# A change to a kernel

A Trainium2 kernel in raw Bass. Each change is traced through the code before it is run; then its result is given, and at the end why.

## The inputs

From the reference program:

~~~python
kernel_name = 'mk_macaron_d1_jaxref_r8_55cd96'
~~~

The reference program's inputs, by name, type and shape:

~~~text
L0_attn_x: float32 [8, 512, 128]
L0_attn_w_qkv: float32 [3072, 128]
L0_attn_w_fproj: float32 [64, 32]
L0_attn_b_fproj: float32 [64]
L0_attn_w_out: float32 [128, 1024]
L0_attn_b_out: float32 [128]
L0_ffn_gate_w: float32 [8, 128]
L0_ffn_we_gate: float32 [8, 128, 128]
L0_ffn_we_up: float32 [8, 128, 128]
L0_ffn_we_down: float32 [8, 128, 128]
L0_ffn_ws_gate: float32 [256, 128]
L0_ffn_ws_up: float32 [256, 128]
L0_ffn_ws_down: float32 [128, 256]
~~~

## The kernel

This version passes the check below. Parts that the changes do not touch are left out, as marked.

~~~python
from contextlib import ExitStack
import concourse.bass as bass
from concourse import mybir
F32 = mybir.dt.float32
F32R = mybir.dt.float32r
BF16 = mybir.dt.bfloat16
I32 = mybir.dt.int32
ALU = mybir.AluOpType
ACT = mybir.ActivationFunctionType
AX = mybir.AxisListType
P = 128
B, T, D = 8, 512, 128
TT = T // P
HEADS, DH = 16, 64
# ... lines 15 to 19 left out
CAPACITY = -(-5 * B * T * TOPK // (4 * E))
EPS = 1e-5
QSCALE = DH ** -0.5
QK = 2
# ... lines 24 to 30 left out
CHUNKS = B // CB
# ... lines 32 to 48 left out
def ffn_units():
    shared, routed = range(NSH), range(NSH, GROUPS)
    first = [(b, g) for gs in (shared, routed) for b in range(CB) for g in gs]
    return first + [(b, g) for b in range(CB, B) for g in range(GROUPS)]
# ... lines 53 to 67 left out
def macaron(nc, x, w_gate_up, w_down, gate_t, w_qk, w_v, w_out, b_out, fproj, bproj,
            rope, fourier, consts, consts_b, codes, rows, out):
    with ExitStack() as ctx:
# ... lines 71 to 74 left out
        x_tok = sb("x_tok", [P, B, TT, D])
# ... lines 76 to 80 left out
        qk_hi = sb("qk_hi", [P, PAIRS, QK, P], F32R)
        qk_lo = sb("qk_lo", [P, PAIRS, QK, P], F32R)
# ... lines 83 to 86 left out
        rope_t = sb("rope_t", [P, 2, T])
        fenc = sb("fenc", [P, T])
# ... lines 89 to 92 left out
        x2_hi = sb("x2_hi", [P, 2, T], F32R)
        x2_lo = sb("x2_lo", [P, 2, T], F32R)
# ... lines 95 to 107 left out
        pt = work[:, 4096:].rearrange("p (g k n) -> p g k n", g=2, k=TT)
        st_qk = work[:, 0:PAIRS * QK * P].rearrange("p (a b n) -> p a b n", a=PAIRS, b=QK)
        st_v = work[:, 2048:2048 + INNER]
        st_gu = work[:, 3072:3072 + 2 * GROUPS * P]
        share = [work[:, first:first + E * T].rearrange("p (h t e n) -> p h t e n", h=2, t=TT, e=HALF_E)
                 for first in (8192, 4096)]
        o_t = sb("o_t", [P, 2, T])
        rec_all = sb("rec_all", [P, 2, T])
# ... lines 116 to 120 left out
        comb_w = sb("comb_w", [P, B * TT, E])
        comb_rows = sb("comb_rows", [P, P])[0:CT * E, :]
        qk_h = sb("qk_h", [P, SETS, QK, T], F32R)
        qk_l = sb("qk_l", [P, SETS, QK, T], F32R)
        turn = sb("turn", [P, 2, QK, T])
        side = sb("side", [P, QK, T])
        side_turned = sb("side_turned", [P, QK, T])
# ... lines 128 to 133 left out
        shift = sb("shift", [P, 2, T], F32R)
        ones_r = sb("ones_r", [P, P], F32R)
        ones_f = sb("ones_f", [P, DH])
        o_raw = sb("o_raw", [P, 3, T])
        den_rows = sb("den_rows", [P, T])
        den_c = sb("den_c", [P, 2, 2, 2])
        rec_c = sb("rec_c", [P, 2, 2, 2, 2])
        den_d = nc.dram_tensor("den_d", (B * PAIRS, 4, T // 2), F32).ap()
        rec_d = nc.dram_tensor("rec_d", (B * PAIRS, 2, T), F32).ap()
        fourier_s, fproj_s = turn[0:NF, 0, 0, :], turn[0:NF, 0, 1, 0:P]
        alone_later = [work[:, 6 * T:7 * T], work[:, 7 * T:8 * T], o_raw[:, 0], o_raw[:, 1]]
        alone_first = [work[:, n * T:(n + 1) * T] for n in range(6)] + [turn[:, 1, 0], turn[:, 1, 1]] + alone_later[2:]
        joined_later = [o_raw[:, 0], o_raw[:, 1], turn[:, 1, 0], turn[:, 1, 1]]
        joined_first = [work[:, n * T:(n + 1) * T] for n in range(8)] + joined_later[2:]
# ... lines 148 to 150 left out
        banks = ctx.enter_context(nc.psum_tensor("banks", [P, 8, T], F32))
        bank = [banks[:, i, :] for i in range(8)]
# ... lines 153 to 160 left out
        def setup_sync(sp):
# ... lines 162 to 172 left out
            for b in range(CB, B):
                sp.dma_start(x_tok[:, b], x[b].rearrange("(t p) d -> p t d", p=P)).then_inc(in_x, 16)
            sp.dma_start(wo[:].rearrange("p g d -> p (g d)"), w_out).then_inc(in_att, 16)
            sp.dma_start(rope_t[:].rearrange("p a t -> p (a t)"), rope).then_inc(in_att, 16)
            sp.dma_start(bo[:], b_out).then_inc(in_att, 16)
            sp.dma_start(own_rows[:], rows).then_inc(in_att, 16)
        def attention_weights(sp):
            sp.dma_start(work[:, 0:PAIRS * QK * P], w_qk).then_inc(in_att, 16)
            sp.dma_start(st_v, w_v).then_inc(in_att, 16)
        def setup_act(act):
            act.wait_ge(in_first, 32)
            act.wait_ge(consts_ready, 5)
            for n in range(2 * CB):
                first = n // 2 * 2 * E
                ins = nc.scalar.activation(gate_hl[:, n, first:first + E], gate_w[:], ACT.Copy)
# ... lines 188 to 195 left out
        def gate_up_high(act, n):
            act.wait_ge(in_ffn, 16)
            nc.scalar.activation(gate_up_part(gu_hi[:].rearrange("p g n -> p (g n)"), n), gate_up_part(st_gu, n),
                                 ACT.Copy).then_inc(w_hi_ready, 1)
        def setup_dve(dve):
# ... lines 201 to 203 left out
            nc.vector.memset(ones_f[:], 1.0).then_inc(consts_ready, 1)
# ... lines 205 to 216 left out
        def fourier_terms(pe, to):
            pe.wait_ge(in_fourier, 48)
            nc.tensor.matmul(to, fproj_s, fourier_s, start=True, stop=True).then_inc(fenc_ps, 1)
        def norm_small(steps, n, tiles):
# ... lines 221 to 227 left out
            elif n == 2:
                steps.mark(nc.vector.tensor_scalar(mean[:], mv[:, :, 0], 0.5, None, ALU.mult))
                steps.mark(nc.vector.tensor_scalar(rs[:], ve[:], 1.0 / D, EPS, ALU.mult, ALU.add))
                steps.mark(nc.vector.tensor_tensor(nt[:, 0, :], mv[:, :, 1], mv[:, :, 1], ALU.mult))
            elif n == 3:
                steps.mark(nc.vector.scalar_tensor_tensor(ve[:], nt[:, 0, :], 0.25, rs[:], ALU.mult, ALU.add))
            elif n == 4:
                steps.mark(nc.vector.tensor_scalar(rsi[:], ve[:].bitcast(I32), 1, None, ALU.logical_shift_right))
            elif n == 5:
                steps.mark(nc.vector.tensor_scalar(rs[:].bitcast(I32), rsi[:], -1, RSQRT_MAGIC, ALU.mult, ALU.add))
            elif n % 3 == 0:
                steps.mark(nc.vector.tensor_tensor(nt[:, 0, :], ve[:], rs[:], ALU.mult))
                steps.mark(nc.vector.tensor_scalar(nt[:, 2, :], rs[:], -0.5, None, ALU.mult))
            elif n % 3 == 1:
                steps.mark(nc.vector.tensor_tensor(nt[:, 1, :], nt[:, 0, :], rs[:], ALU.mult))
            else:
                steps.mark(nc.vector.scalar_tensor_tensor(rs[:], nt[:, 1, :], -3.0, nt[:, 2, :],
                                                          ALU.add, ALU.mult))
        def norm_stage(steps, n, xb):
# ... lines 247 to 252 left out
            else:
                steps.wait()
                for t in range(TT):
                    last = nc.vector.tensor_scalar(xn[:, t, :], xb(t), mean[:, t:t + 1], rs[:, t:t + 1],
                                                   ALU.subtract, ALU.mult)
# ... lines 258 to 264 left out
        def ffn(tag, last, share_d, follow=None):
# ... lines 266 to 270 left out
            G, U, Y = (bank[0], bank[1]), (bank[2], bank[3]), (bank[4], bank[5])
            XT, LP = bank[6], bank[7]
            y_f, log_t = rec_all[:, 0, :], side[:, 0] if last else rec_all[:, 1, :]
            act_g = turn[:, 0] if last else o_t
# ... lines 275 to 281 left out
            def logits_bank(c):
                return (bank[4], LP)[c] if last and c < 2 else XT
            def small_bank(c):
                return bank[5] if last and c == 0 else LP
# ... lines 286 to 291 left out
            def at_least(eng, sem_, n):
                if n > 0:
                    eng.wait_ge(sem_, n)
# ... lines 295 to 303 left out
            def turned_at(i):
                return next((b for b in range(B) if DOWN_AT[last_of(b)] + 1 == i), None)
            def hid(i):
                return hid_first[i % len(hid_first)] if i < WINDOW else hid_later[i % len(hid_later)]
            def used_by(i):
                return max((n for n in range(i) if hid(n) is hid(i)), default=-1)
            def front_ps(b):
                if last and b < 2 * CB:
                    return (bank[4], bank[5], LP, LP)[b]
                return bank[5] if b == 1 else XT
# ... lines 314 to 322 left out
            def pe(pe, ahead=None):
                def front(b):
                    if last and b == CB:
                        pe.wait_ge(att["den_copied"], att["ys"])
# ... lines 327 to 350 left out
                def positions(c):
                    pe.wait_ge(s["masks"], c + 1)
                    to = pos_ps(c)
                    nc.tensor.matmul(to.rearrange("p (t e) -> p t e", e=E), ones_b[:],
                                     count_b[:].unsqueeze(1).broadcast_to([P, CT, E]), start=True, stop=False)
                    for t in range(CT - 1):
                        nc.tensor.matmul(to[:, (t + 1) * E:].rearrange("p (t e) -> p t e", e=E), ones_b[:],
                                         mask_b[:, t:t + 1, :].broadcast_to([P, CT - 1 - t, E]),
                                         start=False, stop=False)
                    ins = nc.tensor.matmul(to, before_b[:], mask_b[:].rearrange("p t e -> p (t e)"),
# ... lines 361 to 366 left out
                def gate_up(i):
# ... lines 368 to 371 left out
                    for dst, j, read, done in ((G[i % 2], g, "silu", "gate_ps"), (U[i % 2], GROUPS + g, "gated", "up_ps")):
# ... lines 373 to 375 left out
                        ins.then_inc(s[done], 1)
# ... lines 377 to 400 left out
                def period(i):
# ... lines 402 to 404 left out
                    if turned_at(i) is not None:
                        transpose_y(turned_at(i))
                    if batch_at(i, FRONT_AT) is not None:
# ... lines 408 to 435 left out
                elif ahead == "turn":
# ... lines 437 to 452 left out
            def fronts_before(b):
                return CB + sum(1 for i in range(DOWN_AT[last_of(b)] + 1) if batch_at(i, FRONT_AT) is not None)
            def logits_before(b):
                return 1 + sum(1 for i in range(DOWN_AT[last_of(b)] + 1) if chunk(i)[0] < CHUNKS and chunk(i)[1] == LOGITS_AT)
            def turns_before(b):
                at = next((i for i in range(N) if batch_at(i, FRONT_AT) == b), -1)
                return sum(1 for i in range(at + 1) if turned_at(i) is not None)
            def act(act, ahead=None):
                def tokens(b):
                    c = b // CB
                    if last and b == 0:
                        act.wait_ge(att["xt_ps"], B)
# ... lines 465 to 478 left out
                def x_high(b):
                    act.wait_ge(s["xt_ps"], b + 1)
                    nc.scalar.activation(xh(b), front_ps(b)[:], ACT.Copy).then_inc(s["x_hi_ready"], 1)
                def copy_logits(c):
                    act.wait_ge(s["logits_t"], c + 1)
                    at_least(act, s["logits"], c)
                    nc.scalar.activation(log_t[0:GATE_ROWS], logits_bank(c)[0:GATE_ROWS], ACT.Copy).then_inc(s["logits_copied"], 1)
# ... lines 486 to 488 left out
                def copy_shares(c):
# ... lines 490 to 492 left out
                    nc.scalar.activation(comb_rows, rows_ps(c), ACT.Copy).then_inc(s["rows_ready"], 1)
# ... lines 494 to 497 left out
                def copy_y(b):
                    act.wait_ge(s["down"], last_of(b) + 1)
                    at_least(act, s["yt_ps"], b)
                    nc.scalar.activation(y_f, Y[b % 2][:], ACT.Copy, scale=0.5).then_inc(s["y_copied"], 1)
                def period(i):
# ... lines 503 to 507 left out
                    if batch_at(i, FRONT_AT) is not None:
                        x_high(batch_at(i, FRONT_AT))
                    if batch_at(i, TOKENS_AT) is not None:
# ... lines 511 to 521 left out
                    if turned_at(i + 1) is not None:
# ... lines 523 to 548 left out
            def dve(dve, ahead=None):
                tt, ts, stt = nc.vector.tensor_tensor, nc.vector.tensor_scalar, nc.vector.scalar_tensor_tensor
                reduce = nc.vector.tensor_reduce
                per_e = lambda ap: ap.unsqueeze(2).broadcast_to([P, CT, E])
                per_tile = lambda ap: ap.unsqueeze(1).broadcast_to([P, CT, E])
# ... lines 554 to 556 left out
                def norm(n, c):
# ... lines 558 to 562 left out
                    else:
                        steps.wait()
                        stt(shift_c[:], mean_c[:], -1.0, rs_c[:], ALU.mult, ALU.mult).then_inc(s["normed"], 1)
                def route(n, c):
# ... lines 567 to 586 left out
                    elif n == 6:
                        routed.mark(tt(probs, exps, per_e(rest), ALU.mult))
# ... lines 589 to 592 left out
                    elif n in (9, 15):
                        routed.mark(tt(equal, equal, per_tile(code[:]), ALU.mult))
# ... lines 595 to 598 left out
                    elif n == 12:
                        routed.mark(stt(others, chosen[:, 0], -4.0, probs, ALU.mult, ALU.add))
# ... lines 601 to 603 left out
                    elif n == 19:
                        dve.wait_ge(s["masks"], c + 1)
                        routed.mark(tt(others, probs, mask_b[:], ALU.mult))
# ... lines 607 to 610 left out
                    elif n == 21:
                        routed.mark(tt(others, others, per_e(first), ALU.mult))
                    elif n == 22:
                        dve.wait_ge(s["pos"], c + 1)
                        routed.mark(tt(count[:], count[:], tile_n[:], ALU.add))
                        stt(comb_w[:, now, :], before_it, float(CAPACITY), others, ALU.is_lt, ALU.mult)\
# ... lines 617 to 622 left out
                def gated(i):
# ... lines 624 to 626 left out
                    tt(hid(i), act_g[:, i % 2, :], U[i % 2][:], ALU.mult).then_inc(s["gated"], 1)
                def first_tokens():
                    dve.wait_ge(s["normed"], 1)
                    for t in range(TT):
                        n = TT + t
                        ins = ts(xn2[1][:, t, :], x_tok[:, 1, t, :], rs_c[:, n:n + 1], shift_c[:, n:n + 1], ALU.mult, ALU.add)
# ... lines 633 to 637 left out
                def period(i):
# ... lines 639 to 643 left out
                    if turned_at(i) is not None:
# ... lines 645 to 647 left out
                    if batch_at(i, FRONT_AT) is not None:
# ... lines 649 to 680 left out
                if not last:
# ... lines 682 to 688 left out
                    dve.wait_ge(in_x, 16 * (B - CB))
# ... lines 690 to 694 left out
            def pool(pool):
                def weighted(i):
# ... lines 697 to 701 left out
                    nc.gpsimd.tensor_tensor(tiled, tiled, share[b % 2][:, (g - NSH) // HALF_E, :, (g - NSH) % HALF_E, :],
                                            ALU.mult).then_inc(s["weighted"], 1)
# ... lines 704 to 708 left out
            def sync(sp):
# ... lines 710 to 712 left out
                def share_in(b):
# ... lines 714 to 719 left out
                    for h in range(2):
                        of = share_d[c, b % CB, :, HALF_E * h:HALF_E * (h + 1), :].unsqueeze(0)
                        sp.dma_start(share[b % 2][:, h], of.broadcast_to([P, TT, HALF_E, P]))\
# ... lines 723 to 738 left out
                if last:
                    for b in range(B - 3, B):
                        store(b)
                    sp.wait_ge(stored, 16 * B)
            return dict(tensor=pe, scalar=act, vector=dve, gpsimd=pool, sync=sync, x_done=s["x_done"], s=s, units=N)
        def attention():
            s = {n: sem(f"att_{n}") for n in (
                "xn_ready", "xt_ps", "x_hi_ready", "x_lo_ready", "k_ps", "qk_ps", "roped",
                "turned", "with_fourier", "k_sum", "q_sum", "k_high", "q_high", "low", "v_ps", "v_ready",
                "max_ps", "maxes", "shift_ps", "shift_ready", "scores", "probs", "o_ps", "o_copied",
                "den_ps", "den_copied", "den_out", "den_in", "rec_ready", "rec_out", "o_ready",
                "y_ps", "y_done", "bias_added", "early_roped", "norms", "last_applied", "late_sum", "early_sum", "early_norm")}
            rec_in = (sem("att_rec_in0"), sem("att_rec_in1"))
            SA, SB, M2 = (banks[:, i:i + 2, :] for i in (0, 2, 4))
            S = (SB, SA, SB, SA)
            O, W, OW = bank[6], bank[7], banks[:, 6:8, :]
            M = (M2, OW, M2, OW)
            KQ, MT, XT = SA, SB[:, 0, 0:P], SB[:, 1, :]
            OWN = (slice(0, DH), slice(DH, P))
            Q, K = 0, 1
            N = B * PAIRS
            HALF = T // 2
            W_ALL = 3 + PAIRS + 2
            PERIODS = range(0, N)
            QK_FROM, V_FROM = -40, -14
            EARLY_NORM_AT = {-15: range(0, 4), -14: range(4, 7), -13: range(7, 10), -12: range(10, 13), -11: range(13, 16)}
            EARLY_FRONT_AT = -9
            EARLY_PART_AT = {-8: (0, K), -7: (0, Q), -5: (1, K), -4: (1, Q), 9: (2, K), 10: (2, Q)}
            EARLY_MAXIMA_AT, EARLY_TURN_AT, EARLY_VALUES_AT = (4, 5, 6, 7), 8, (11, 12, 13)
            EARLY_HIGH_AT = {-1: (0, K), 1: (0, Q), 9: (1, K), 10: (1, Q)}
            STATS_AT = {-6: range(0, 5), -3: range(5, 10), -2: range(10, 15), -1: range(15, 20)}
            SMALL_AT = {0: (1, 2), 1: (3, 4), 2: (5, 6), 11: range(7, 11), 12: range(11, LN_STAGES)}
            END_STATS_AT = {5: range(0, 4), 6: range(4, 8)}
            END_AT = {p: (n,) for n, p in enumerate([p for p in range(7, 28) if p % PAIRS != 4], 1) if n < LN_STAGES}
            def at_least(eng, sem_, n):
                if n > 0:
                    eng.wait_ge(sem_, n)
            ORDER = (2, 3, 0, 1)
            def own_bank(g):
# ... lines 778 to 783 stand in the diff
                n = p + 3
                return (n // (2 * TT), n // TT % 2, n % TT) if 0 <= n < B * 2 * TT else None
            def front_at(p):
                return (p + 4) // PAIRS if (p + 4) % PAIRS == 0 and 1 <= (p + 4) // PAIRS < B else None
            def qk_high(act, b):
                act.wait_ge(in_att, 16 * 6)
                pair = bass.ds(b, 1)
                nc.scalar.activation(qk_hi[:, pair], st_qk[:, pair], ACT.Copy).then_inc(w_hi_ready, 1)
            def qk_low(dve, b):
                dve.wait_ge(w_hi_ready, b + 4)
                pair = bass.ds(b, 1)
                nc.vector.tensor_tensor(qk_lo[:, pair], st_qk[:, pair], qk_hi[:, pair],
                                        ALU.subtract).then_inc(w_lo_ready, 1)
            def sets(g):
                return (g + 1) % SETS
            def early_pe(pe, k):
                if k == EARLY_FRONT_AT:
                    pe.wait_ge(s["early_norm"], 1)
                    pe.wait_ge(ffn1["s"]["rows_ready"], CHUNKS)
                    front(0, W)
                if k in EARLY_PART_AT:
                    g, part = EARLY_PART_AT[k]
                    pe.wait_ge(w_lo_ready, 4 + g)
                    pe.wait_ge(s["x_lo_ready"], 1)
                    if part == K:
                        at_least(pe, s["roped"], g)
                        at_least(pe, s["shift_ready"], g - 1)
                    else:
                        pe.wait_ge(s["early_roped"], g + 1)
                    project(g, part, W).then_inc(s["k_ps" if part == K else "qk_ps"], 1)
                if k in EARLY_MAXIMA_AT:
                    qt = EARLY_MAXIMA_AT.index(k)
                    if qt == 0:
                        pe.wait_ge(s["k_high"], 1)
                        pe.wait_ge(s["q_high"], 1)
                        pe.wait_ge(s["roped"], 2)
                        pe.wait_ge(ffn1["x_done"], B - 1)
                    at_least(pe, s["maxes"], qt)
                    maxima_products(0, qt, banks[:, 6:8, :])
                if k == EARLY_TURN_AT:
                    pe.wait_ge(s["maxes"], TT)
                    nc.tensor.transpose(W[:, 0:P], neg_max[:, 0, :], ident[:]).then_inc(s["shift_ps"], 1)
                if k in EARLY_VALUES_AT:
# ... lines 827 to 830 left out
                    at_least(pe, s["v_ready"], n)
# ... lines 832 to 834 left out
            def early_norm(dve, n):
                norm_count.eng = dve
                last = norm_stage(norm_count, n, lambda t: x_tok[:, 0, t, :])
                if last is not None:
                    last.then_inc(s["early_norm"], 1)
            def early_act(act, k):
                if k >= QK_FROM and (k - QK_FROM) % 4 == 0 and (k - QK_FROM) // 4 < PAIRS:
                    qk_high(act, (k - QK_FROM) // 4)
                if k - V_FROM in (0, 1):
                    cols = slice((k - V_FROM) * T, (k - V_FROM + 1) * T)
                    nc.scalar.activation(v_hi[:, cols], st_v[:, cols], ACT.Copy).then_inc(w_hi_ready, 1)
                if k == EARLY_FRONT_AT:
                    act.wait_ge(s["xt_ps"], 1)
                    nc.scalar.activation(x2_hi[:, 0], W, ACT.Copy).then_inc(s["x_hi_ready"], 1)
                if k in EARLY_HIGH_AT:
                    g, part = EARLY_HIGH_AT[k]
                    high(act, g, part)
                if k in EARLY_VALUES_AT:
                    copy_values(act, EARLY_VALUES_AT.index(k) - len(EARLY_VALUES_AT))
            def high(act, g, part):
                act.wait_ge(s["k_sum" if part == K else "q_sum"], g + 1)
                nc.scalar.activation(qk_h[:, sets(g), part], turn[:, g % 2, part], ACT.Copy)\
                  .then_inc(s["k_high" if part == K else "q_high"], 1)
            def copy_values(act, p):
# ... lines 859 to 861 left out
                nc.scalar.activation(v_all[:, t, half * T:(half + 1) * T], W, ACT.Copy).then_inc(s["v_ready"], 1)
            def maxima_products(g, qt, to):
                for h in range(2):
                    ins = nc.tensor.matmul(to[:, h, :], qk_h[OWN[h], sets(g), Q, qt * P:(qt + 1) * P],
                                           qk_h[OWN[h], sets(g), K, :], start=True, stop=True)
                ins.then_inc(s["max_ps"], 1)
            def value_products(p):
                b, half, t = value_tile(p)
                cols, tok = slice(half * T, (half + 1) * T), slice(t * P, (t + 1) * P)
                for n, (a, w) in enumerate(((x2_hi, v_hi), (x2_lo, v_hi), (x2_hi, v_lo))):
                    ins = nc.tensor.matmul(W, a[:, b % 2, tok], w[:, cols], start=(n == 0), stop=(n == 2))
# ... lines 873 to 875 left out
            def spread(g, of):
                return nc.vector.tensor_tensor(shift[:, g % 2, :].rearrange("p (t q) -> p t q", t=TT),
                                               of.unsqueeze(1).broadcast_to([P, TT, P]),
                                               own_rows[:].unsqueeze(2).broadcast_to([P, TT, P]), ALU.mult)
# ... lines 880 to 882 left out
            def small_step(n, size, mean_of, rs_of, shift_of):
                if n < LN_STAGES - 1:
                    norm_small(steps, n, size)
                else:
                    steps.wait()
                    nc.vector.scalar_tensor_tensor(shift_of[:], mean_of[:], -1.0, rs_of[:], ALU.mult,
                                                   ALU.mult).then_inc(s["norms"], 1)
            def early_dve(dve, k):
# ... lines 891 to 893 left out
                if k - V_FROM in (0, 1):
                    cols = slice((k - V_FROM) * T, (k - V_FROM + 1) * T)
# ... lines 896 to 902 left out
                if k == EARLY_FRONT_AT:
                    x_low(dve, 0, W)
                if k in EARLY_PART_AT:
                    g, part = EARLY_PART_AT[k]
                    dve.wait_ge(s["k_ps" if part == K else "qk_ps"], g + 1)
                    at_least(dve, s["turned"], 64 * g)
                    at_least(dve, s["low"], g - 1)
                    nc.vector.tensor_tensor(turn[:, g % 2, part], W, rope_t[:, 0, :], ALU.mult)
                    nc.vector.tensor_tensor(side[:, part], W, rope_t[:, 1, :], ALU.mult)\
                      .then_inc(s["early_roped" if part == K else "roped"], 1)
                if k in EARLY_MAXIMA_AT:
                    qt = EARLY_MAXIMA_AT.index(k)
                    dve.wait_ge(s["max_ps"], qt + 1)
                    maxima_of(0, qt, banks[:, 6:8, :]).then_inc(s["maxes"], 1)
                if k == EARLY_TURN_AT:
                    dve.wait_ge(s["shift_ps"], 1)
                    spread(0, W[:, 0:P]).then_inc(s["shift_ready"], 1)
                for n in STATS_AT.get(k, ()):
                    if n % TT == 0:
                        dve.wait_ge(ffn1["x_done"], 2 + n // TT)
                    statistics(dve, n, stats_all, 1)
                for n in SMALL_AT.get(k, ()):
                    small_step(n, LATER, mean_all, rs_all, shift_all)
            def early_pool(pool_, k):
                pool(pool_, k)
            def front(b, to):
                for t in range(TT):
                    ins = nc.tensor.transpose(to[:, t * P:(t + 1) * P], xn[:, t, :], ident[:])
                ins.then_inc(s["xt_ps"], 1)
            def project(g, part, to):
                x = g // PAIRS % 2
                for n, (w, a) in enumerate(((qk_hi, x2_hi), (qk_lo, x2_hi), (qk_hi, x2_lo))):
                    ins = nc.tensor.matmul(to, w[:, g % PAIRS, part, :], a[:, x], start=(n == 0), stop=(n == 2))
                return ins
            def x_low(dve, b, of):
                dve.wait_ge(s["x_hi_ready"], b + 1)
                nc.vector.tensor_tensor(x2_lo[:, b % 2], of, x2_hi[:, b % 2],
                                        ALU.subtract).then_inc(s["x_lo_ready"], 1)
            def pe(pe, tail=None):
# ... lines 942 to 954 stand in the diff
                        pe.wait_ge(s["k_high"], g + 1)
                        pe.wait_ge(s["q_high"], g + 1)
                    if qt == 1:
                        pe.wait_ge(s["v_ready"], min(g + 2, B * 2 * TT))
                        at_least(pe, s["den_copied"], g - 3)
                        at_least(pe, s["y_done"], g - 5)
                    else:
# ... lines 962 to 967 stand in the diff
                    at_least(pe, s["probs"], p * TT + 1)
                    nc.tensor.transpose(MT, neg_max[:, g % 2, :], ident[:]).then_inc(s["shift_ps"], 1)
                def scores(g, kt):
                    n = g * TT + kt
                    if kt == 0:
                        pe.wait_ge(s["low"], g + 1)
                        at_least(pe, s["probs"], n - 1)
                    if kt == 0 and g == 0:
                        pe.wait_ge(s["shift_ready"], 1)
                    if kt == 1:
                        at_least(pe, s["probs"], n - 1)
                        pe.wait_ge(s["roped"], min(g + 3, N))
                    if kt == 2:
                        pe.wait_ge(s["probs"], n - 1)
                        pe.wait_ge(s["shift_ready"], min(g + 2, N))
                        pe.wait_ge(s["x_lo_ready"], min((g + 4) // PAIRS + 1, B))
                    if kt == 3:
                        pe.wait_ge(s["probs"], n - 1)
                        pe.wait_ge(s["roped"], min(g + 4, N))
                    keys = slice(kt * P, (kt + 1) * P)
                    for i, (k, q) in enumerate(((qk_h, qk_h), (qk_h, qk_l), (qk_l, qk_h))):
                        for h in range(2):
                            nc.tensor.matmul(S[kt][:, h, :], k[OWN[h], sets(g), K, keys],
                                             q[OWN[h], sets(g), Q, :], start=(i == 0), stop=False)
                    if kt == 0:
                        pe.wait_ge(s["shift_ready"], g + 1)
                    for h in range(2):
                        ins = nc.tensor.matmul(S[kt][:, h, :], ones_r[OWN[h], :], shift[OWN[h], g % 2, :],
                                               start=False, stop=True)
                    ins.then_inc(s["scores"], 1)
                def apply_v(g, kt):
                    if kt == ORDER[0]:
                        pe.wait_ge(s["probs"], (g + 1) * TT)
                        pe.wait_ge(s["v_ready"], min(g + TT, B * 2 * TT))
                        if own_bank(g):
                            pe.wait_ge(s["maxes"], min((g + 2) * TT + 3, N * TT))
                        else:
                            pe.wait_ge(s["maxes"], min((g + 3) * TT, N * TT))
                            pe.wait_ge(s["y_done"], g - 3)
                        at_least(pe, s["o_copied"], g)
                    for h in range(2):
                        n = 2 * (g % PAIRS) + h
                        ins = nc.tensor.matmul(o_bank(g)[OWN[h], :], v_all[:, kt, n * DH:(n + 1) * DH],
                                               pt[:, g % 2, kt, h * T:(h + 1) * T], start=(kt == ORDER[0]), stop=(kt == ORDER[-1]))
                    if kt == ORDER[1]:
                        ins.then_inc(s["last_applied"], 1)
# ... lines 1014 to 1027 stand in the diff
                    pe.wait_ge(s["o_ready"], g + 1)
                    pe.wait_ge(s["o_copied"], min(p, N))
                    at_least(pe, s["y_done"], g)
                    for t in range(TT):
                        ins = nc.tensor.matmul(O[:, t * P:(t + 1) * P], o_t[:, g % 2, t * P:(t + 1) * P],
                                               wo[:, g % PAIRS, :], start=True, stop=True)
                    ins.then_inc(s["y_ps"], 1)
                def period(p):
                    new, nxt, last = p + 3, p + 1, p - 1
                    if exists(nxt):
                        maxima(nxt, 0)
                    if exists(last):
                        scores(last, 2)
                    if exists(nxt):
                        maxima(nxt, 1)
                    if exists(last):
                        scores(last, 3)
                    else:
                        scores(p, 0)
                    if exists(nxt):
                        maxima(nxt, 2)
                    if exists(last):
                        scores(p, 0)
                    else:
                        scores(p, 1)
                    if exists(nxt):
                        maxima(nxt, 3)
                    if exists(last):
                        scores(p, 1)
                    if exists(last):
                        for kt in ORDER:
                            apply_v(last, kt)
                    if exists(p - 2):
                        denominators(p - 2, p)
                    if exists(nxt):
                        turn_maxima(nxt, p)
                    if p == JOIN_LOGITS_AT:
                        ffn2["tensor"](pe, "logits")
                    if front_at(p) is not None:
                        pe.wait_ge(s["xn_ready"], front_at(p))
                        at_least(pe, s["probs"], p * TT + 1)
                        front(front_at(p), XT)
                    if exists(new) and new > 0:
                        project_both(new, p)
                    if exists(p - 4):
                        project_out(p - 4, p)
                    if value_tile(p):
# ... lines 1075 to 1080 stand in the diff
                    for p in PERIODS:
                        period(p)
                    scores(N - 1, 2)
                    scores(N - 1, 3)
                    denominators(N - 2, N - 1)
                    ffn2["tensor"](pe, "turn")
                    for kt in ORDER:
                        apply_v(N - 1, kt)
                elif tail == 0:
                    project_out(N - 4, N)
                elif tail == 1:
                    denominators(N - 1, N)
                elif tail == 3:
                    project_out(N - 3, N)
                elif tail == 5:
                    project_out(N - 2, N)
                elif tail == 10:
                    project_out(N - 1, N)
            def act(act, tail=None):
                def x_high(b):
                    act.wait_ge(s["xt_ps"], b + 1)
                    nc.scalar.activation(x2_hi[:, b % 2], XT, ACT.Copy).then_inc(s["x_hi_ready"], 1)
                def exponentials(g, kt):
                    act.wait_ge(s["scores"], g * TT + kt + 1)
                    if kt == 0:
                        at_least(act, s["early_sum"], g - 1)
                    if kt == 2:
                        at_least(act, s["den_ps"], g - 1)
                    nc.scalar.activation(pt[:, g % 2, kt, :], S[kt].rearrange("p h q -> p (h q)"),
                                         ACT.Exp, scale=QSCALE).then_inc(s["probs"], 1)
                def normalise_tokens(b):
                    late = b - 1 - LATER // TT
                    act.wait_ge(s["norms"], 1 + (late >= 0))
                    act.wait_ge(s["xt_ps"], b)
                    rs_of, shift_of = (rs_end, shift_end) if late >= 0 else (rs_all, shift_all)
                    for t in range(TT):
                        n = (late if late >= 0 else b - 1) * TT + t
                        ins = nc.scalar.activation(xn[:, t, :], x_tok[:, b, t, :], ACT.Identity,
                                                   scale=rs_of[:, n:n + 1], bias=shift_of[:, n:n + 1])
                    ins.then_inc(s["xn_ready"], 1)
                def copy_o(g):
                    act.wait_ge(s["o_ps"], g + 1)
                    at_least(act, s["o_ready"], g - 2)
                    nc.scalar.activation(o_raw[:, g % 3], o_bank(g), ACT.Copy).then_inc(s["o_copied"], 1)
# ... lines 1125 to 1131 stand in the diff
                    ahead, last = p + 2, p - 1
                    if exists(last):
                        exponentials(last, 2)
                        exponentials(last, 3)
                    if exists(p):
                        exponentials(p, 0)
                        exponentials(p, 1)
                    if exists(ahead):
                        high(act, ahead, K)
                        high(act, ahead, Q)
                    if exists(last):
                        copy_o(last)
                    if exists(p - 2):
                        copy_den(p - 2)
                    if p == JOIN_LOGITS_AT:
                        ffn2["scalar"](act, "logits")
                    if p == JOIN_TOKENS_AT:
                        ffn2["scalar"](act, "tokens")
                    if p == JOIN_FRONTS_AT:
                        ffn2["scalar"](act, "high")
                    if front_at(p) is not None:
                        x_high(front_at(p))
                    if value_tile(p):
                        copy_values(act, p)
                    if front_at(p + 1) is not None:
                        normalise_tokens(front_at(p + 1))
                if tail is None:
                    for p in PERIODS:
                        period(p)
                    exponentials(N - 1, 2)
                    exponentials(N - 1, 3)
                    copy_den(N - 2)
                    ffn2["scalar"](act, "exps")
                    copy_o(N - 1)
                elif tail == 1:
# ... lines 1167 to 1177 stand in the diff
                    if qt == 0:
                        at_least(dve, s["shift_ps"], g - 1)
                    maxima_of(g, qt, M[qt]).then_inc(s["maxes"], 1)
                def spread_maxima(g):
                    dve.wait_ge(s["shift_ps"], g + 1)
                    at_least(dve, s["scores"], (g - 1) * TT)
                    spread(g, MT).then_inc(s["shift_ready"], 1)
                def reciprocals(g):
                    dve.wait_ge(s["den_in"], 16 * (g + 1))
                    at_least(dve, s["rec_out"], 16 * (g - 1))
                    nc.vector.reciprocal(rec_c[:, g % 2], den_c[:]).then_inc(s["rec_ready"], 1)
                def late_sum(g):
                    dve.wait_ge(s["last_applied"], g + 1)
                    nc.vector.tensor_tensor(pt[:, g % 2, 2, :], pt[:, g % 2, 2, :], pt[:, g % 2, 3, :],
                                            ALU.add).then_inc(s["late_sum"], 1)
                def residual(g):
                    dve.wait_ge(s["y_ps"], g + 1)
                    dve.wait_ge(s["bias_added"], g // PAIRS + 1)
                    at_least(dve, s["y_done"], g)
                    xb = x_tok[:, g // PAIRS].rearrange("p t d -> p (t d)")
                    nc.vector.tensor_tensor(xb, O, xb, ALU.add).then_inc(s["y_done"], 1)
                def end_norm(p):
                    for t in END_STATS_AT.get(p, ()):
                        statistics(dve, t, stats_c, B - CB)
                    for n in END_AT.get(p, ()):
                        if n == LN_STAGES - 1:
                            steps.wait()
                            steps.mark(nc.vector.tensor_copy(rs_end[:], rs_c[:]))
                        small_step(n, CT, mean_c, rs_c, shift_end)
                def period(p):
                    new, nxt = p + 3, p + 1
                    if exists(nxt):
                        for qt in range(TT):
                            maxima(nxt, qt)
                    if exists(p - 3):
                        reciprocals(p - 3)
                    end_norm(p)
                    if p in JOIN_STATS_AT or p in JOIN_NORM_AT:
                        ffn2["vector"](dve, p)
# ... lines 1217 to 1222 left out
                    if front_at(p) is not None:
# ... lines 1224 to 1228 left out
                if tail is None:
                    dve.wait_ge(ffn1["x_done"], B)
# ... lines 1231 to 1247 left out
            def pool(pool, early=None):
                def fourier_part(g, part, roped, n):
                    pool.wait_ge(roped, g + 1)
                    nc.gpsimd.tensor_tensor(turn[:, g % 2, part], turn[:, g % 2, part], fenc[:],
                                            ALU.add).then_inc(s["with_fourier"], 1)
                def turned_part(g, part, done, n):
                    pool.wait_ge(s["turned"], 64 * (g + 1))
                    pool.wait_ge(s["with_fourier"], 2 * g + n)
                    nc.gpsimd.tensor_tensor(turn[:, g % 2, part], turn[:, g % 2, part], side_turned[:, part],
                                            ALU.add).then_inc(done, 1)
                def low(g, part, high):
                    pool.wait_ge(high, g + 1)
                    return nc.gpsimd.tensor_tensor(qk_l[:, sets(g), part], turn[:, g % 2, part], qk_h[:, sets(g), part],
                                                   ALU.subtract)
                def early_sum(g):
                    pool.wait_ge(s["o_ps"], g + 1)
                    pool.wait_ge(s["late_sum"], g + 1)
                    nc.gpsimd.tensor_tensor(pt[:, g % 2, 3, :], pt[:, g % 2, 0, :], pt[:, g % 2, 1, :],
                                            ALU.add).then_inc(s["early_sum"], 1)
                def normalise(g):
# ... lines 1268 to 1270 left out
                    nc.gpsimd.tensor_tensor(o_t[:, g % 2], o_raw[:, g % 3], rec_all[:, g % 2],
                                            ALU.mult).then_inc(s["o_ready"], 1)
                def bias(b):
                    if b:
                        pool.wait_ge(s["xn_ready"], b)
                    else:
                        pool.wait_ge(ffn1["x_done"], B)
                    nc.gpsimd.tensor_tensor(x_tok[:, b], x_tok[:, b], bo[:].unsqueeze(1).broadcast_to([P, TT, D]),
                                            ALU.add).then_inc(s["bias_added"], 1)
                def period(p):
# ... lines 1281 to 1285 left out
                    if exists(ahead):
                        turned_part(ahead, K, s["k_sum"], 1)
                        turned_part(ahead, Q, s["q_sum"], 2)
                    if exists(p - 1):
                        early_sum(p - 1)
                    if exists(ahead):
                        low(ahead, K, s["k_high"])
                        low(ahead, Q, s["q_high"]).then_inc(s["low"], 1)
                    if exists(new):
                        fourier_part(new, K, s["roped"], 1)
                        fourier_part(new, Q, s["roped"], 2)
                if early is not None:
                    if early == -6:
                        pool.wait_ge(fenc_ready, 1)
                        fourier_part(0, K, s["early_roped"], 1)
                    elif early == -4:
                        fourier_part(0, Q, s["roped"], 2)
                    elif early == -2:
                        turned_part(0, K, s["k_sum"], 1)
                    elif early == 0:
                        turned_part(0, Q, s["q_sum"], 2)
                        low(0, K, s["k_high"])
                    elif early == 1:
                        low(0, Q, s["q_high"]).then_inc(s["low"], 1)
                    elif early == 4:
                        fourier_part(1, K, s["early_roped"], 1)
                    elif early == 6:
                        fourier_part(1, Q, s["roped"], 2)
                    elif early == 8:
                        turned_part(1, K, s["k_sum"], 1)
                    elif early == 9:
                        turned_part(1, Q, s["q_sum"], 2)
                    return
                low(1, K, s["k_high"])
                low(1, Q, s["q_high"]).then_inc(s["low"], 1)
                fourier_part(2, K, s["early_roped"], 1)
                fourier_part(2, Q, s["roped"], 2)
# ... lines 1323 to 1329 left out
            def sync(sp, tail=False):
                half = DH // 2
                def turn_partitions(g):
                    sp.wait_ge(s["roped"], g + 1)
                    at_least(sp, s["q_sum"], g)
                    for h in range(2):
                        for a in range(2):
                            first = h * DH + a * half
                            sp.dma_start(side_turned[first:first + half],
                                         side[h * DH + 1 - a:(h + 1) * DH:2]).then_inc(s["turned"], 16)
# ... lines 1340 to 1342 left out
                def reciprocals_in(g):
                    sp.wait_ge(s["rec_out"], 16 * (g + 1))
                    at_least(sp, s["o_ready"], g - 1)
                    for h in range(2):
                        sp.dma_start(rec_all[h * DH:(h + 1) * DH, g % 2],
                                     rec_d[g, h:h + 1].broadcast_to([DH, T])).then_inc(rec_in[g % 2], 16)
# ... lines 1349 to 1371 left out
            return dict(tensor=pe, scalar=act, vector=dve, gpsimd=pool, sync=sync, y_done=s["y_done"], ys=N,
                        xt_ps=s["xt_ps"], den_ps=s["den_ps"], den_copied=s["den_copied"], xn_ready=s["xn_ready"],
# ... lines 1374 to 1405 left out
def kernel(L0_attn_x, L0_attn_w_qkv, L0_attn_w_fproj, L0_attn_b_fproj, L0_attn_w_out, L0_attn_b_out,
# ... lines 1407 to 1416 left out
    qk = wqkv[0:QK].reshape(QK, PAIRS, P, D).transpose(3, 1, 0, 2)
# ... lines 1418 to 1421 left out
    fproj = a(L0_attn_w_fproj).T
    freqs = np.float32(10000.0) ** (-np.arange(0, DH, 2, dtype=np.float32) / np.float32(DH))
    pos = np.arange(T, dtype=np.float32)
    angles = (pos[:, None] * freqs[None, :]).astype(np.float32).astype(np.float64)
    cos = np.repeat(np.cos(angles), 2, axis=1).T
    sin = np.repeat(np.sin(angles), 2, axis=1).T * np.where(np.arange(DH) < half, -1.0, 1.0)[:, None]
# ... lines 1428 to 1434 left out
    before = np.triu(np.ones((P, P), np.float32), 1)
    codes = np.broadcast_to((E - np.arange(E))[None, :], (P, E)).astype(np.float32)
    rows = (np.arange(P)[:, None] % DH == np.arange(TT)[None, :]).astype(np.float32)
    bf = ml_dtypes.bfloat16
    arrays = {
# ... lines 1440 to 1442 left out
        "gate_t": a(L0_ffn_gate_w).T,
        "w_qk": qk.reshape(P, -1),
        "w_v": wqkv[2].reshape(INNER, D).T,
        "w_out": a(L0_attn_w_out).reshape(D, PAIRS, P).transpose(2, 1, 0).reshape(P, -1),
        "b_out": np.broadcast_to(a(L0_attn_b_out)[None, :], (P, D)),
# ... lines 1448 to 1462 left out
    out = nc.dram_tensor("out", (B, T, D), F32, kind="ExternalOutput").ap()
# ... lines 1464 to 1466 left out
~~~

## The check

Each version is built for the chip and then run in the instruction-level simulator with its race detector on. The run must end, and the outputs must be finite and agree with the reference within bounds. A version can fail by a data race, a semaphore race, a deadlock, NaN or inf, wrong values, a read of memory that it has not written, or a refusal by the build. The simulator fills memory that was never written with NaN and refuses most reads of bytes that still belong to an earlier tile.

## Change 1, to the kernel above

~~~diff
--- before.py
+++ after.py
@@ -778,6 +778,8 @@
                 return g < N - 2
             def o_bank(g):
                 return bank[4] if own_bank(g) else O
+            def den_bank(g):
+                return bank[5] if own_bank(g + 1) else W
             def exists(g):
                 return 0 <= g < N
             def value_tile(p):
@@ -942,13 +944,12 @@
                 def values(p):
                     pe.wait_ge(s["x_lo_ready"], value_tile(p)[0] + 1)
                     at_least(pe, s["v_ready"], p + 3)
-                    at_least(pe, s["den_copied"], p - 1)
                     value_products(p)
                 def project_both(g, p):
                     pe.wait_ge(s["x_lo_ready"], g // PAIRS + 1)
                     pe.wait_ge(s["roped"], g)
                     at_least(pe, s["probs"], p * TT + 2)
-                    project(g, K, KQ[:, K, :])
+                    project(g, K, KQ[:, K, :]).then_inc(s["k_ps"], 1)
                     project(g, Q, KQ[:, Q, :]).then_inc(s["qk_ps"], 1)
                 def maxima(g, qt):
                     if qt == 0:
@@ -962,6 +963,7 @@
                         pe.wait_ge(s["maxes"], g * TT + (0, 0, 1, 2)[qt])
                     if qt == 0:
                         at_least(pe, s["o_copied"], g - 2)
+                        at_least(pe, s["den_copied"], g - 3)
                     maxima_products(g, qt, M[qt])
                 def turn_maxima(g, p):
                     pe.wait_ge(s["maxes"], (g + 1) * TT)
@@ -1014,14 +1016,15 @@
                     if kt == ORDER[-1]:
                         ins.then_inc(s["o_ps"], 1)
                 def denominators(g, p):
-                    pe.wait_ge(s["v_ready"], min(p + 3, B * 2 * TT))
+                    if den_bank(g) is W:
+                        pe.wait_ge(s["v_ready"], B * 2 * TT)
+                        pe.wait_ge(s["maxes"], N * TT)
                     at_least(pe, s["den_copied"], g)
-                    pe.wait_ge(s["maxes"], min((p + 2) * TT, N * TT))
                     pe.wait_ge(s["late_sum"], g + 1)
                     pe.wait_ge(s["early_sum"], g + 1)
                     for kt in (2, 3):
                         for h in range(2):
-                            ins = nc.tensor.matmul(W[OWN[h], :], ones_f[:], pt[:, g % 2, kt, h * T:(h + 1) * T],
+                            ins = nc.tensor.matmul(den_bank(g)[OWN[h], :], ones_f[:], pt[:, g % 2, kt, h * T:(h + 1) * T],
                                                    start=(kt == 2), stop=(kt == 3))
                     ins.then_inc(s["den_ps"], 1)
                 def project_out(g, p):
@@ -1075,6 +1078,7 @@
                         values(p)
                     if p == JOIN_FRONTS_AT:
                         pe.wait_ge(s["o_copied"], p)
+                        pe.wait_ge(s["den_copied"], p - 1)
                         ffn2["tensor"](pe, "fronts")
                 if tail is None:
                     pe.wait_ge(ffn1["x_done"], B)
@@ -1125,7 +1129,7 @@
                 def copy_den(g):
                     act.wait_ge(s["den_ps"], g + 1)
                     at_least(act, s["den_out"], 16 * g)
-                    nc.scalar.activation(den_rows[:], W, ACT.Copy).then_inc(s["den_copied"], 1)
+                    nc.scalar.activation(den_rows[:], den_bank(g), ACT.Copy).then_inc(s["den_copied"], 1)
                     act.wait_ge(s["den_copied"], g + 1)
                     act.dma_start(den_d[g].rearrange("(h a) n -> h (a n)", h=2), den_rows[0:P:DH, :]).then_inc(s["den_out"], 16)
                 def period(p):
@@ -1167,11 +1171,12 @@
                     copy_den(N - 1)
             def dve(dve, tail=None):
                 def rope(g):
-                    dve.wait_ge(s["qk_ps"], g + 1)
                     at_least(dve, s["low"], g - 1)
                     dve.wait_ge(s["turned"], 64 * g)
-                    for to, part in ((turn[:, g % 2], 0), (side[:], 1)):
-                        ins = nc.vector.tensor_tensor(to, KQ, rope_t[:, part:part + 1, :].broadcast_to([P, QK, T]), ALU.mult)
+                    for part, done in ((K, s["k_ps"]), (Q, s["qk_ps"])):
+                        dve.wait_ge(done, g + 1)
+                        nc.vector.tensor_tensor(turn[:, g % 2, part], KQ[:, part, :], rope_t[:, 0, :], ALU.mult)
+                        ins = nc.vector.tensor_tensor(side[:, part], KQ[:, part, :], rope_t[:, 1, :], ALU.mult)
                     ins.then_inc(s["roped"], 1)
                 def maxima(g, qt):
                     dve.wait_ge(s["max_ps"], g * TT + qt + 1)
~~~

### Trace

1. Hunks, in order.
   - `den_bank(g)` gives bank 5 when `own_bank(g + 1)`, otherwise W (bank 7).
   - `values` loses its `den_copied >= p - 1` wait.
   - `project_both` gains an increment of `k_ps` on the K product.
   - `maxima` at qt 0 gains `den_copied >= g - 3`.
   - `denominators` waits on `v_ready` and `maxes` only when its bank is W, and writes `den_bank(g)`.
   - The join of the fronts gains `den_copied >= p - 1`.
   - `copy_den` reads `den_bank(g)`.
   - `rope` becomes four half-size VectorE instructions, K first, waiting on `k_ps` and then `qk_ps`.

2. Constants. HEADS is 16 with two heads per pair (`n = 2 * (g % PAIRS) + h`), so PAIRS is 8 and N is 64. `own_bank(g + 1)` holds for g <= 60. Denominators 0..60 therefore use bank 5, and 61, 62 and 63 use W. `W = bank[7]` is the same Python object that `den_bank` returns, so `is W` is true exactly for the last three.

3. Is bank 5 free when the denominators start?
   - Its other user in attention is M2, banks 4 and 5, written by `maxima` at qt 0 and 2. In period p, PE issues `maxima(p+1, 2)`, later `apply_v(p-1)`, then `denominators(p-2)`.
   - The own-bank branch of `apply_v` waits for `maxes >= min((g+2)*TT+3, N*TT)` with g = p-1. At p = 2 that is 15, which is `maxima(3, 2)` reduced. At p = 30 it is 127, which is `maxima(31, 2)`. At p = 62 it is 255, which is `maxima(63, 2)`.
   - The VectorE read of bank 5 has ended on the same PE queue before the denominator writes. The qt 3 reduction may still be running, but it reads banks 6 and 7.

4. Can the next maxima overwrite denominators that are not yet copied? `maxima(p+2, 0)` in period p+1 waits for `den_copied >= (p+2)-3 = p-1`, and the copy of `den(p-2)` is the one that brings the count to p-1. At p = 2, `maxima(4, 0)` waits for 1. At p = 61, `maxima(63, 0)` waits for 60, the copy of `den(59)`. `den(60)` in period 62 is followed by no maxima at all. Both the bytes and the bank conflict between a ScalarE read and a PE write are ordered.

5. Do ScalarE's copy of bank 4 and PE's write of bank 5 collide? The Trainium skill's PSUM page makes the collision a matter of bank and quadrant, so a read of bank 4 beside a write of bank 5 is allowed. A later write to bank 5 by the same PE waits for `den_copied >= g` as well, so denominators never overlap their predecessor's copy.

6. `denominators` dropped `maxes >= (p+2)*TT`. Did a later write of W or O depend on it?
   - `values(p)` writes W and `project_out` writes O, which `maxima(p+1, 3)` filled.
   - Before either, `turn_maxima(p+1, p)` waits for `maxes >= (p+2)*TT`, the identical number. At p = 5 it is 28, at p = 60 it is 248.
   - In period 63 there is no `turn_maxima`, but `den(61)` is in W and keeps `maxes >= 256` before `project_out(59)`. The dependency is carried throughout.

7. `values` dropped its `den_copied` wait. `value_tile(p)` exists for p + 3 < 64, so the last values are at p = 60. The first denominators in W come at p = 63. No copy of W by `copy_den` can be pending when values write it. Going the other way, `den(61)` waits for `v_ready >= 64`, all value copies. `v_ready` for the maxima at qt 1 keeps its own wait of g + 2, that is p + 3, the count after `values(p-1)`.

8. The switch from bank 5 to W. `den(61)` waits for `den_copied >= 61`, `den(62)` for 62, and the tail `den(63)` for 63. `copy_den(g)` uses the same function of g, so reader and writer agree for 60, 61, 62 and 63. `exponentials(g, 2)` still waits on `den_ps`, which still increments once per g.

9. The second FFN also uses bank 5, through `front_ps(1)`, `small_bank(0)` and `Y[1]`.
   - At the join, `o_copied >= p` frees bank 4, and the new `den_copied >= p - 1` frees bank 5 of `den(p-2)`.
   - The value of `JOIN_FRONTS_AT` is left out. Fronts in banks 4 and 5 need it after the last M2 maxima, so 62 or 63. At 62 the wait is 61, the copy of `den(60)`, the last in bank 5. At 63 it is 62, also covered.
   - Logits need the fronts and come later in the queue. Use of LP by front 2 keeps its `den_copied >= ys` wait.

10. Does the new wait at qt 0 close a cycle? ScalarE in period p runs `copy_o(p-1)` and directly after it `copy_den(p-2)`. PE in period p+1 already waited on that `copy_o`. `copy_den(p-2)` needs `den_ps` from PE period p, already issued, and `den_out` of the previous row, a DMA from ScalarE's own queue. `den(p-2)` itself needs `late_sum` and `early_sum` of p-2, which were required before. Up to p = 60 the old `values(p)` demanded the very same count p-1 at the end of period p, so there the demand is later now.

11. The count of `k_ps`. Early parts give (0,K), (1,K), (2,K), so it stands at 3. `project_both` starts at new = 3 in period 0 and raises it to 4, and `rope(3)` waits for 4. At g = 63 it waits for 64 and gets 64. Early VectorE waits need at most 3, and every increment is on the PE in issue order. The name is already in the dictionary.

12. Banks in the split `rope`. KQ is SA, with Q in bank 0 and K in bank 1. VectorE may read bank 1 while PE writes Q into bank 0, which are different banks. The Q reads come after `qk_ps`. PE returns to SA only in scores kt 1 and 3, which wait on `roped`, incremented by the fourth instruction after both parts. The next `project_both(g)` also waits for `roped >= g`.

13. Operands in `rope`. `turn[:, g % 2, part]`, `side[:, part]`, `KQ[:, part, :]` and `rope_t[:, 0 or 1, :]` are all [128, 512] fp32, with one PSUM input and one SBUF input. That matches the early code's form. The waits on `low >= g - 1` and `turned >= 64 * g` precede all four writes, so the old turn and side data are consumed first. K is 1 and Q is 0 in both producer and consumer. Pool and the DMAs still wait on `roped`, after the last of four results on a strict FIFO engine.

14. Weighing. The riskiest new access is `denominators` writing bank 5 between two uses by the maxima. It is closed ahead by `apply_v`'s `maxes` wait and behind by `at_least(pe, s["den_copied"], g - 3)`. The remaining uncertainty lies in the omitted join constants and FFN phases, where the printed waits fit. The forecast is that the version passes.

Verdict before the run: it passes the check (chance of passing: 91 in 100).

### Result

The version passed the check. It also gave the right result on a Trainium2 chip.

## Why change 1 passed

A near version failed with a data race:

~~~text
PsumBankConflict: PSUM bank conflict (core 0): Activation READ(banks) and the earlier PE WRITE(banks) both use PSUM bank 5, partitions 0-31, and nothing orders them: the earlier instruction is PE instruction #4865 and engine Activation is only synchronized with PE instructions through #4852.
Prior Instruction I-14659 :  PE Matmult out=[dt.float32@banks_set+2944:[[4096, 128], [1, 128]]] in=[dt.float32@ident_set:[[128, 128], [1, 128]], dt.float32@xn_odd_set+384:[[512, 128], [1, 128]]] start_tensor_calc=True stop_tensor_calc=True is_transpose=True tile_size=(128, 128) tile_position=(0, 0)  update:S[f2_xt_ps]++1
[cut]
~~~

From that version to this one:

~~~diff
--- before.py
+++ after.py
@@ -1079,4 +1079,5 @@
                     if p == JOIN_FRONTS_AT:
                         pe.wait_ge(s["o_copied"], p)
+                        pe.wait_ge(s["den_copied"], p - 1)
                         ffn2["tensor"](pe, "fronts")
                 if tail is None:
~~~

`den_bank(g)` puts denominators 0..60 in bank 5. In attention that bank alternates with the M2 maxima: `apply_v` waits for the qt 2 reduction before the denominators are written. `at_least(pe, s["den_copied"], g - 3)` waits for their copy before the next maxima.

The easiest place to break is the hand-over to the second FFN, because `front_ps(1)` is also `bank[5]`. At the join, `pe.wait_ge(s["o_copied"], p)` covers only `copy_o(p - 1)`. ScalarE runs `copy_den(p - 2)` after that copy, so its read of bank 5 can still be pending. The added `pe.wait_ge(s["den_copied"], p - 1)` covers it, since the copy of denominators p-2 brings the count to p-1.

The near version lacks exactly this line. Its message names a PE transpose at `banks_set+2944`, which is 5*512 + 384: the last quarter of bank 5. It updates `f2_xt_ps`, so it is an FFN front. The Activation read in bank 5 is likely `copy_den(p - 2)`; the cut message does not print that instruction.

The rule comes from the message: two engines on one bank and partitions need an order. The Trainium skill's PSUM page states the same by bank and quadrant, reads included. The passing version was also right on the chip; the near version on a chip is not run.

The trace in hindsight. Step 9 decided it: the new join wait frees bank 5 of `den(p-2)`, and the near version fails without it. Step 14 ranked another place as riskiest, the maxima, closed in steps 3 and 4; no run removes that wait.

Step 12 is false in "PE returns to SA only in scores kt 1 and 3": `project_both` writes SA too, as the step itself goes on to say, and `ffn2` has `G` in `bank[0]` and `bank[1]`.

Step 9 inferred "62 or 63" for the left-out `JOIN_FRONTS_AT`. The result does not print the value, but it settles that the version's real value is safe in the simulator. It also settles the doubt about left-out FFN phases for this check.

To carry over. When a result moves to another PSUM bank, list every later user of that bank, a following phase's first writes included. Check that each is ordered after the last copy out of it, by its own wait or one carried from earlier, not only after a neighbouring copy that the same engine issues earlier.
